# A change to a kernel

A Trainium2 kernel in raw Bass. Each change is traced through the code before it is run; then its result is given, and at the end why.

## The inputs

From the reference program:

~~~python
kernel_name = 'mk_macaron_d1_jaxref_r8_d968ab'
_drawn_inputs = setup_inputs
def setup_inputs(seed: int=0):
    np.random.seed(seed)
    _w = jnp.asarray
    def _L0_attn_setup():
        import jax, jax.numpy as jnp
        import numpy as np
        D_MODEL = 128
        N_HEADS = 4
        N_KV_HEADS = 2
        HEAD_DIM = D_MODEL // N_HEADS
        N_REP = N_HEADS // N_KV_HEADS
        EPS_RMS = 1e-06
        EPS_NORM = 1e-12
        def _rmsnorm(x, w):
            var = jnp.mean(jnp.square(x), axis=-1, keepdims=True)
            return x * jax.lax.rsqrt(var + EPS_RMS) * w
        def _l2norm(x):
            n = jnp.sqrt(jnp.sum(jnp.square(x), axis=-1, keepdims=True))
            return x / jnp.maximum(n, EPS_NORM)
        key = jax.random.key(seed)
        ks = jax.random.split(key, 8)
        B, L = (2, 512)
        s = 0.02
        return {'x': jax.random.normal(ks[0], (B, L, D_MODEL), dtype=jnp.float32), 'norm_w': jnp.ones((D_MODEL,), dtype=jnp.float32), 'Wq': jax.random.normal(ks[1], (D_MODEL, N_HEADS * HEAD_DIM), dtype=jnp.float32) * s, 'Wk': jax.random.normal(ks[2], (D_MODEL, N_KV_HEADS * HEAD_DIM), dtype=jnp.float32) * s, 'Wv': jax.random.normal(ks[3], (D_MODEL, N_KV_HEADS * HEAD_DIM), dtype=jnp.float32) * s, 'Wo': jax.random.normal(ks[4], (N_HEADS * HEAD_DIM, D_MODEL), dtype=jnp.float32) * s, 'gate': jnp.asarray(0.1, dtype=jnp.float32), 'log_temperature': jnp.asarray(np.log(10.0), dtype=jnp.float32)}
    _L0_attn_in = _L0_attn_setup()
    def _L0_ffn_setup():
        import jax, jax.numpy as jnp
        import numpy as np
        DIM = 128
        HIDDEN = 384
        SCALE = 1.0 / 127.0
        def _dequant(w_int, dtype):
            return w_int.astype(dtype) * jnp.asarray(SCALE, dtype)
        key = jax.random.key(seed)
        k_x, k_g, k_u, k_d = jax.random.split(key, 4)
        x = jax.random.normal(k_x, (4, 256, DIM), dtype=jnp.float32)
        w_gate = jax.random.randint(k_g, (HIDDEN, DIM), -127, 128, dtype=jnp.int32)
        w_up = jax.random.randint(k_u, (HIDDEN, DIM), -127, 128, dtype=jnp.int32)
        w_down = jax.random.randint(k_d, (DIM, HIDDEN), -127, 128, dtype=jnp.int32)
        return {'x': x, 'w_gate': w_gate, 'w_up': w_up, 'w_down': w_down}
    _L0_ffn_in = _L0_ffn_setup()
    _d = {'L0_attn_x': _L0_attn_in['x'], 'L0_attn_norm_w': _L0_attn_in['norm_w'], 'L0_attn_Wq': _L0_attn_in['Wq'], 'L0_attn_Wk': _L0_attn_in['Wk'], 'L0_attn_Wv': _L0_attn_in['Wv'], 'L0_attn_Wo': _L0_attn_in['Wo'], 'L0_attn_gate': _L0_attn_in['gate'], 'L0_attn_log_temperature': _L0_attn_in['log_temperature'], 'L0_ffn_w_gate': _L0_ffn_in['w_gate'], 'L0_ffn_w_up': _L0_ffn_in['w_up'], 'L0_ffn_w_down': _L0_ffn_in['w_down']}
    _x0 = _d['L0_attn_x']
    _d['L0_attn_x'] = jax.random.normal(jax.random.fold_in(jax.random.key(seed), 1), (8, 1024, 128), dtype=_x0.dtype)
    del _x0
    return _d
def setup_inputs(seed=0):
    import zlib
    import numpy as np
    out = dict(_drawn_inputs(seed))
    spreads = {'L0_attn_norm_w': (1.0, 0.6)}
    factors = {'L0_attn_Wq': 64.0, 'L0_attn_Wk': 64.0, 'L0_attn_Wv': 64.0, 'L0_attn_Wo': 64.0}
    for name, (base, spread) in spreads.items():
        noise = np.random.default_rng([zlib.crc32(name.encode()), seed]).standard_normal(out[name].shape)
        drawn = base * np.exp(spread * noise) if base else spread * noise
        out[name] = jnp.asarray(drawn.astype(out[name].dtype))
    for name, factor in factors.items():
        out[name] = (out[name] * factor).astype(out[name].dtype)
    return out
~~~

## The kernel

This version passes the check below. Parts that the changes do not touch are left out, as marked.

~~~python
import concourse.bass as bass
from concourse import mybir
from contextlib import ExitStack
dt = mybir.dt
ALU = mybir.AluOpType
ACT = mybir.ActivationFunctionType
AXX = mybir.AxisListType.X
def macaron_kernel(nc, x, norm_w, wq, wk, wv, wo, gate, log_temp, w_gate, w_up, w_down, out):
    f32, f16, bf16, i32 = dt.float32, dt.float16, dt.bfloat16, dt.int32
    P = 128
    B, L, D = x.shape
    HID = w_gate.shape[0]
    NJ = HID // P
    DQ, DK = wq.shape[1], wk.shape[1]
# ... lines 15 to 17 left out
    TPC = 4
    CH = TPC * P
    NT = B * L // P
    NC = NT // TPC
    TPB = L // P
    QCS = L // CH
    LN_EPS, RMS_EPS, L2_MIN = 1e-5, 1e-6, 1e-12
    QSCALE = 64.0
    HOT = 32.0
    MASKED = -3e38
    xt = x.rearrange("b l d -> (b l) d").rearrange("(t p) d -> p t d", p=P)
    ot = out.rearrange("b l d -> (b l) d").rearrange("(t p) d -> p t d", p=P)
    ctx = ExitStack()
    with ctx:
        def sb(name, shape, d=f32):
            return ctx.enter_context(nc.sbuf_tensor(name, shape, d))
        def sem(name):
            return ctx.enter_context(nc.semaphore(name))
        X = sb("X", [P, NT, D])
        ident16 = sb("ident16", [P, P], f16)
        ident32 = sb("ident32", [P, P])
        causal = sb("causal", [P, P], bf16)
        ones32 = sb("ones32", [P, HD])
        eps_ln = sb("eps_ln", [P, TPC])
        eps_rms = sb("eps_rms", [P, TPC])
        one = sb("one", [P, TPC])
        minus = sb("minus", [P, TPC])
        nhalf = sb("nhalf", [P, TPC])
        w_int = sb("w_int", [P, 3 * NJ, P], i32)
        w_flt = sb("w_flt", [P, 3 * NJ, P])
        w_nat = sb("w_nat", [P, 2, 3 * NJ, P], f16)
        WT = sb("WT", [P, 2, 3 * NJ, P], f16)
        qkvo = sb("qkvo", [P, DQ + 2 * DK + D])
        QKVO = sb("QKVO", [P, 2, DQ + 2 * DK + D], f16)
        NQKV = DQ + 2 * DK
# ... lines 53 to 55 left out
        pw = sb("pw", [P, 4])
        ipw = sb("ipw", [P, 4])
# ... lines 58 to 61 left out
        k_silu = sb("k_silu", [P, 1])
        k_isilu = sb("k_isilu", [P, 1])
        k_ffn = sb("k_ffn", [P, 1])
        k_lim = sb("k_lim", [P, 1])
        k_exp = sb("k_exp", [P, 1])
        k_wo = sb("k_wo", [P, 1])
        gate_t = sb("gate_t", [P, 1])
# ... lines 69 to 79 stand in the diff
        H = [sb(f"H{i}", [P, NJ, CH]) for i in range(2)]
        HH = [sb(f"HH{i}", [P, NJ - NW, CH], f16) for i in range(2)]
# ... lines 82 to 102 left out
        PVS = sb("PVS", [P, 2, CH])
        RD = sb("RD", [P, CH])
# ... lines 105 to 107 left out
        ON = sb("ON", [P, CH])
        OH = sb("OH", [P, CH], f16)
        OL = sb("OL", [P, CH], f16)
        ps = ctx.enter_context(nc.psum_tensor("ps", [P, 8, CH], f32))
        bank = [ps[:, 2 * i:2 * i + 2, :] for i in range(4)]
        G, U = ps[:, 0:NJ, :], ps[:, NJ:2 * NJ, :]
        XP = bank[3][:, 0, :]
        DN = bank[3][:, 1, :].rearrange("p (t d) -> p t d", t=TPC)
        SCORES = bank[0:2]
        PVD = bank[2][:, :, :]
# ... lines 118 to 136 stand in the diff
            return w_bank[r].bitcast(f16).rearrange("p (j n) -> p j n", n=P)[:, 0:hi - lo, :]
# ... lines 138 to 146 left out
        def pipeline(eng, ops, early=(), after={}, end=0):
            lo, hi = min(o for o, _ in ops), max(o for o, _ in ops)
            first = 2 - lo
            last = NC - hi - end
            first += (last - first) % 2
            def step(k, c):
                for off, op in ops:
                    if 0 <= k + off < NC and (op, k + off) not in early:
                        op(k + off, c + off)
            def single(i):
                step(i, i)
                if i in after:
                    after[i]()
            for i in range(-hi, first):
                single(i)
            with eng.Fori(0, (last - first) // 2) as it:
                for u in range(2):
                    step(first + u, it * 2 + (first + u))
            for i in range(last, NC - lo):
                single(i)
        def tiles(c):
            return X[:, bass.ds(c * TPC, TPC), :] if not isinstance(c, int) else \
                X[:, c * TPC:(c + 1) * TPC, :]
# ... lines 170 to 173 left out
        def o_norm(e, m, first=False):
            e.wait_ge(a_pvc, 2 * m + 2)
            if not first:
                e.wait_ge(a_ol, m)
# ... lines 178 to 212 stand in the diff
                e.wait_ge(s_up, g + 1)
                if k >= 2 or ph:
                    e.wait_ge(s_dn, g - 1)
                e.scalar_tensor_tensor(H[k % 2][:, :, :], SG[:, :, :], k_isilu[:, 0:1], U,
                                       ALU.mult, ALU.mult).then_inc(s_h, 1)
            def residual(k, c):
# ... lines 219 to 288 stand in the diff
                if k >= 1 or ph:
                    e.wait_ge(s_h, g)
                e.activation(SG[:, :, :], G, ACT.Silu, scale=k_silu[:, 0:1]).then_inc(s_silu, 1)
            def h_hi(k, c):
# ... lines 293 to 322 stand in the diff
                    for a, (wp, xp) in enumerate(passes):
                        i = e.matmul(out[:, j, :], WT[:, wp, w * NJ + j, :], XT[k % 2][:, xp, :],
                                     start=a == 0, stop=a == len(passes) - 1)
# ... lines 326 to 332 stand in the diff
                    e.wait_ge(s_wt, 1)
                    if low:
                        e.wait_ge(s_wtl, 2)
                if ph and k == 0:
                    e.wait_ge(a_exp, 2 * NG * B)
                products(k, 0, G).then_inc(s_gate, 1)
            def up(k, c):
# ... lines 340 to 345 left out
                if ph and k == 0:
                    e.wait_ge(a_pvc, 4 * B)
                products(k, 1, U).then_inc(s_up, 1)
            def down(k, c):
                g = c + NC * ph
                e.wait_ge(s_hl, g + 1)
                if k >= 1 or ph:
                    e.wait_ge(s_res, g)
# ... lines 354 to 361 stand in the diff
                    for t in range(TPC):
                        e.matmul(DN[:, t, :],
# ... lines 364 to 366 left out
                for j in range(NW):
                    for t in range(TPC):
                        i = e.matmul(DN[:, t, :], H[k % 2][:, j, t * P:(t + 1) * P], WD[:, j, :],
# ... lines 370 to 387 stand in the diff
                    i_ = e.matmul(dst[:, t * P:(t + 1) * P], o_[:, t * P:(t + 1) * P],
                                  QKVO[:, wp, NQKV:], start=a == 0, stop=a == 2)
            return i_
# ... lines 391 to 402 left out
        def bank_uses(shift):
# ... lines 404 to 413 left out
            USE = {}
# ... lines 415 to 429 left out
            def await_read(e, k, b, u):
                n, s, v = USE[k, u]
                e.wait_ge(s, at_batch(s, k, b, v))
# ... lines 433 to 436 left out
        def att_pe(e, shift, first_half=None):
# ... lines 438 to 476 left out
            def use(k, b, u):
# ... lines 478 to 495 left out
                elif u[0] == "m":
# ... lines 497 to 503 left out
                    if kb == half:
                        i_ = e.matmul(dst[:, t * P:(t + 1) * P], causal[:, :], ident16[:, :],
# ... lines 506 to 513 stand in the diff
                e.wait_ge(s_silu, NC)
# ... lines 515 to 528 left out
            def step(k, b):
                for g in range(NG):
# ... lines 531 to 536 left out
                    weigh(k, b, g)
# ... lines 538 to 552 stand in the diff
                n = width(g)
                G = b * NG + g
                for hp in range(2):
# ... lines 556 to 558 left out
                    e.activation(PT[g % 2][:, 2 * hp:2 * hp + 2, 0:n], SCORES[hp][:, :, 0:n], ACT.Exp,
                                 scale=k_exp[:, 0:1]).then_inc(a_exp, 1)
            def x_hi(m, half):
                e.wait_ge(a_xn, m + 1)
                if m is not half:
                    e.wait_ge(d_x[half], (m - half) * 8)
                e.activation(AS[half][:, 0, :, :], AN[half][:, :, :], ACT.Copy).then_inc(a_xh, 1)
# ... lines 566 to 589 left out
            if first is not None:
# ... lines 591 to 593 left out
                elif what == "qkv_out":
                    qkv_out(0, half, None, None, half)
                else:
# ... lines 597 to 603 stand in the diff
                    if g == 0 and k >= 1:
# ... lines 605 to 612 left out
                        o_hi(e, b * 2 - 1)
# ... lines 614 to 620 stand in the diff
                                x_hi(2 + half, half)
# ... lines 622 to 631 left out
        def att_pool(e, first=None):
# ... lines 633 to 650 left out
            def x_lo(m, half):
                e.wait_ge(a_xh, m + 1)
                e.tensor_tensor(AS[half][:, 1, :, :], AN[half][:, :, :], AS[half][:, 0, :, :],
                                ALU.subtract).then_inc(a_xl, 1)
# ... lines 655 to 670 left out
            def step(k, b):
                m0 = 2 * (b + 1)
                nxt = k + 1 < B
                later = k + 2 < B
                if later:
                    rstds(m0 + 2, 0)
# ... lines 677 to 684 stand in the diff
                    stack_lo(m0, 0)
                    stack_lo(m0 + 1, 1)
                o_lo(e, b * 2)
# ... lines 688 to 695 stand in the diff
                if not (isinstance(m, int) and m < 2):
                    e.wait_ge(a_coef, 5 * m - 5)
                if not (isinstance(m, int) and m < 1):
                    e.wait_ge(a_stat, 2 * m)
                for t in range(TPC):
                    i = e.bn_stats(abns[:, t, :], tile(c, t))
                i.then_inc(a_stat, 1)
                e.wait_ge(a_stat, 2 * m + 1)
                e.memset(bridge[:, :], 0.0)
                for t in range(TPC):
                    i = e.bn_aggr(AMV[half][:, t, :], abns[:, t, :])
                i.then_inc(a_stat, 1)
            def normalise(m, c, half, part=(0, TPC)):
# ... lines 709 to 800 left out
            def step(k, b):
                m0 = (b + 1) * 2
                nxt = k + 1 < B
                later = k + 2 < B
                if later:
                    stats(m0 + 2, m0 + 2, 0)
# ... lines 807 to 813 stand in the diff
                    sums(m0, 0)
# ... lines 815 to 828 left out
                if later:
                    normalise(m0 + 2, m0 + 2, 0)
                    normalise(m0 + 3, m0 + 3, 1)
# ... lines 832 to 838 stand in the diff
                    add_norm(m0 + 3, m0 + 3, 1)
# ... lines 840 to 842 left out
        def is_hot(e):
            e.wait_ge(s_hot, 1)
            return e.value_load(hotflag[0:1, 0:1], min_val=0, max_val=1)
        def by_heat(e, att, hot, rest=lambda: None):
            with e.If(hot < 1):
                att(e, False)
                rest()
# ... lines 850 to 855 stand in the diff
                e.wait_ge(a_cp, 2 * m - 2)
            e.dma_start(AXT[m % 2].rearrange("p s (t n) -> p (s t) n", n=P),
                        AS[m % 2].rearrange("p s t n -> p (s t) n"), transpose=True)\
                .then_inc(d_x[m % 2], 16)
        def turn(e, shift):
# ... lines 861 to 881 left out
        def _(e):
            e.dma_start(X[:, 0:TPC, :], xt[:, 0:TPC, :]).then_inc(s_xin[0], 16)
            e.dma_start(w_int[:, 0:NJ, :], w_gate.rearrange("(j p) d -> p j d", p=P)).then_inc(s_w, 16)
            e.dma_start(w_int[:, NJ:2 * NJ, :], w_up.rearrange("(j p) d -> p j d", p=P))\
                .then_inc(s_w, 16)
# ... lines 887 to 905 stand in the diff
            e.memset(ident32[:, :], 0.0)
# ... lines 907 to 918 left out
            for m in (ident16, ident32):
                e.affine_select(out=m[:, :], in_=m[:, :], compare_op=ALU.not_equal, fill=1.0, base=0,
# ... lines 921 to 937 stand in the diff
        def _(e):
            e.dma_start(qkvo[:, 0:DQ], wq).then_inc(s_wo_in, 16)
            e.dma_start(qkvo[:, DQ:DQ + DK], wk).then_inc(s_wo_in, 16)
            e.dma_start(qkvo[:, DQ + DK:NQKV], wv).then_inc(s_wo_in, 16)
            e.dma_start(qkvo[:, NQKV:], wo).then_inc(s_wo_in, 16)
            e.dma_start(normw[:, :], norm_w.rearrange("(p a) -> p a", a=1)).then_inc(s_wo_in, 16)
            e.dma_start(gate_t[:, :], bass.AP(gate.tensor, 0, on_all)).then_inc(s_wo_in, 16)
# ... lines 945 to 968 stand in the diff
            def link(i):
# ... lines 970 to 976 stand in the diff
                            ALU.max, apply_absolute_value=True)
# ... lines 978 to 983 left out
            e.tensor_reduce(colmax[:, 3:4], qkvo[:, NQKV:], AXX, ALU.max, apply_absolute_value=True)\
# ... lines 985 to 990 stand in the diff
            link(e.tensor_scalar(m4[:, 2:3].bitcast(i32), m4[:, 1:2].bitcast(i32), 0x7f800000, None,
                                 ALU.bitwise_and))
# ... lines 993 to 1052 stand in the diff
            e.wait_ge(s_wprep, 1)
            e.matmul(bank[0][0:4, 0, 0:P], colmax[:, 0:4], ident32[:, :], is_transpose=True,
                     start=True, stop=True)
            e.matmul(bank[0][0:1, 1, 0:P], colmax[:, 4:5], ident32[:, :], is_transpose=True,
                     start=True, stop=True).then_inc(s_wpe, 1)
# ... lines 1058 to 1079 stand in the diff
            with e.If(low < 1):
# ... lines 1081 to 1085 left out
def kernel(**inputs):
# ... lines 1087 to 1091 left out
    for name in _INS:
# ... lines 1093 to 1096 left out
        args.append(nc.dram_tensor(f"in_{name}", a.shape, mybir.dt.from_np(a.dtype),
                                   kind="ExternalInput").ap())
    shape = arrays["in_L0_attn_x"].shape
    args.append(nc.dram_tensor("result", shape, mybir.dt.float32, kind="ExternalOutput").ap())
# ... lines 1101 to 1103 left out
~~~

## The check

Each version is built for the chip and then run in the instruction-level simulator with its race detector on. The run must end, and the outputs must be finite and agree with the reference within bounds. A version can fail by a data race, a semaphore race, a deadlock, NaN or inf, wrong values, a read of memory that it has not written, or a refusal by the build. The simulator fills memory that was never written with NaN and refuses most reads of bytes that still belong to an earlier tile. The race detector takes semaphore waits and drains, with what follows from them, as order. Queue order serves between TensorE's matmuls and transposes, except in the row-tile case below; on another engine it does not order a compute instruction's write after an earlier compute instruction's read, whatever the distance. It also counts as data races, when nothing orders them, two engines on one PSUM bank and 32-partition quadrant, reads included; two matmuls from different row tiles of one tiling mode into one bank and quadrant; and two Pool instructions in which different Q7 cores both read or both write the same 16 partitions, the cores being counted from each operand's start partition. A wait on an engine's compute instruction covers its earlier compute instructions. Most reads of SBUF or PSUM bytes last written under another tensor's name are refused, padding included.

## Change 1, to the kernel above

~~~diff
--- before.py
+++ after.py
@@ -69,11 +69,13 @@
         lt_t = sb("lt_t", [P, 1])
         bns = sb("bns", [P, TPC, 6])
         MV = [sb(f"MV{i}", [P, TPC, 2]) for i in range(2)]
-        RS = [sb(f"RS{i}", [P, TPC]) for i in range(2)]
-        NM = [sb(f"NM{i}", [P, TPC]) for i in range(2)]
-        NB = [sb(f"NB{i}", [P, TPC]) for i in range(2)]
+        NE = 6
+        RS, NM, NB = [[sb(f"{n}{i}", [P, TPC]) for i in range(2 + NE)] for n in ("RS", "NM", "NB")]
         XN = [sb(f"XN{i}", [P, TPC, P]) for i in range(2)]
         XT = [sb(f"XT{i}", [P, 2, CH], f16) for i in range(2)]
+        w_words = w_int.rearrange("p j n -> p (j n)")
+        XS = [w_words[:, i * CH:(i + 1) * CH].bitcast(f16).rearrange("p (s t n) -> p s t n", s=2, t=TPC)
+              for i in range(2)]
         NW = 1
         WD = sb("WD", [P, NW, P])
         SG = sb("SG", [P, NJ, CH])
@@ -118,19 +120,20 @@
         MB = [bank[3][:, i, :] for i in range(2)]
         w_bank = [bank[2][:, 0, :], bank[2][:, 1, :], bank[3][:, 1, :], bank[1][:, 1, :]]
         w_parts = [(0, 2 * NJ), (2 * NJ, 3 * NJ), (3 * NJ, 3 * NJ + 8), (3 * NJ + 8, 6 * NJ)]
-        s_xin = [sem(f"s_xin{i}") for i in range(2)]
+        loads = [(0, 1), (1, 2), (2, 4), (4, 8), (8, 12), (12, 16)]
+        s_xin = [sem(f"s_xin{i}") for i in range(len(loads))]
         s_low, s_wtl = sem("s_low"), sem("s_wtl")
         (s_w, s_wo_in, s_one, s_wready, s_wprep, s_wt, s_wpe, s_kact, s_const, s_hot) = [sem("s_" + n) for n in (
             "w", "wo_in", "one", "wready", "wprep", "wt", "wpe", "kact", "const", "hot")]
-        (s_stat, s_rstd, s_xn, s_xp, s_xh, s_xl, s_gate, s_up, s_silu, s_h, s_hh, s_hl, s_dn,
+        (s_stat, s_rstd, s_xn, s_xh, s_xl, s_gate, s_up, s_silu, s_h, s_hh, s_hl, s_dn,
          s_res, s_out, s_wd) = [sem("s_" + n) for n in (
-            "stat", "rstd", "xn", "xp", "xh", "xl", "gate", "up", "silu", "h", "hh", "hl", "dn",
+            "stat", "rstd", "xn", "xh", "xl", "gate", "up", "silu", "h", "hh", "hl", "dn",
             "res", "out", "wd")]
         (a_stat, a_rstd, a_coef, a_xn, a_y, a_xh, a_xl, a_sq, a_ss, a_inv, a_qn, a_hi, a_h2, a_lo, a_full,
          a_free, a_cp, a_s, a_exp, a_pv, a_pvc, a_rd, a_on, a_oh, a_ol, a_mx, a_last) = [sem("a_" + n) for n in (
             "stat", "rstd", "coef", "xn", "y", "xh", "xl", "sq", "ss", "inv", "qn", "hi", "h2", "lo",
             "full", "free", "cp", "s", "exp", "pv", "pvc", "rd", "on", "oh", "ol", "mx", "last")]
-        d_x, d_t, d_u = [[sem(f"{n}{i}") for i in range(2)] for n in ("d_x", "d_t", "d_u")]
+        d_f, d_x, d_t, d_u = [[sem(f"{n}{i}") for i in range(2)] for n in ("d_f", "d_x", "d_t", "d_u")]
         w16 = WT[:, :, :, :].rearrange("p s j n -> p (s j) n")
         def w_part(r):
             lo, hi = w_parts[r]
@@ -178,35 +181,59 @@
             e.reciprocal(RD[:, :], PVS[:, 1, :]).then_inc(a_rd, 1)
             e.wait_ge(a_rd, m + 1)
             e.tensor_tensor(ON[:, :], PVS[:, 0, :], RD[:, :], ALU.mult).then_inc(a_on, 1)
+        def last_reciprocal(e, half):
+            m = 2 * B - 1
+            cols = slice(half * CH // 2, (half + 1) * CH // 2)
+            e.wait_ge(a_pvc, 2 * m + 2)
+            e.wait_ge(a_ol, m)
+            i = e.reciprocal(RD[:, cols], PVS[:, 1, cols])
+            if half:
+                i.then_inc(a_rd, 1)
+                e.wait_ge(a_rd, m + 1)
+                e.tensor_tensor(ON[:, :], PVS[:, 0, :], RD[:, :], ALU.mult).then_inc(a_on, 1)
         def o_hi(e, m):
             e.wait_ge(a_on, m + 1)
             e.activation(OH[:, :], ON[:, :], ACT.Copy).then_inc(a_oh, 1)
         def o_lo(e, m):
             e.wait_ge(a_oh, m + 1)
             e.tensor_tensor(OL[:, :], ON[:, :], OH[:, :], ALU.subtract).then_inc(a_ol, 1)
-        def ffn_dve(e, ph, when=None, after={}, end=0):
+        def slot(k):
+            return 2 + k if k < NE else k % 2
+        def loaded(e, c):
+            for i, (lo, hi) in enumerate(loads):
+                if lo <= c < hi:
+                    e.wait_ge(s_xin[i], 16)
+        def ffn_dve(e, ph, only=None, after={}, end=0):
             def stats(k, c):
-                if ph == 0:
-                    e.wait_ge(s_xin[k % 2], (c - k % 2) * 8 + 16)
+                if ph == 0 and isinstance(c, int):
+                    loaded(e, c)
                 g = c + NC * ph
                 if k >= 1 or ph:
-                    e.wait_ge(s_stat, 2 * g)
+                    e.wait_ge(s_stat, 3 * g - 1)
                 for t in range(TPC):
                     i = e.bn_stats(bns[:, t, :], tile(c, t))
                 i.then_inc(s_stat, 1)
             def sums_there(k, c):
-                g = c + NC * ph
-                e.wait_ge(s_stat, 2 * g + 1)
-                if k >= 2 or ph:
-                    e.wait_ge(s_rstd, 4 * g - 4)
+                e.wait_ge(s_stat, 3 * (c + NC * ph) + 1)
             def aggregate(k, c):
                 for t in range(TPC):
                     i = e.bn_aggr(MV[k % 2][:, t, :], bns[:, t, :])
                 i.then_inc(s_stat, 1)
-            def x_lo(k, c):
-                e.wait_ge(s_xh, c + NC * ph + 1)
-                e.tensor_tensor(XT[k % 2][:, 1, :], XP, XT[k % 2][:, 0, :], ALU.subtract)\
-                    .then_inc(s_xl, 1)
+            def scaled(k, c):
+                g = c + NC * ph
+                e.wait_ge(s_stat, 3 * g + 2)
+                if ph and k < NE + 2:
+                    e.wait_ge(s_xn, NC)
+                elif k >= NE + 2:
+                    e.wait_ge(s_xn, g - 1)
+                e.tensor_scalar(NM[slot(k)][:, :], MV[k % 2][:, :, 0], -1.0, None, ALU.mult)
+                e.tensor_scalar(RS[slot(k)][:, :], MV[k % 2][:, :, 1], LN_EPS, None, ALU.add)\
+                    .then_inc(s_stat, 1)
+            def moments(k, c):
+                stats(k, c)
+                sums_there(k, c)
+                aggregate(k, c)
+                scaled(k, c)
             def hidden(k, c):
                 g = c + NC * ph
                 e.wait_ge(s_silu, g + 1)
@@ -219,70 +246,75 @@
                 e.wait_ge(s_dn, c + NC * ph + 1)
                 e.scalar_tensor_tensor(tiles(c), DN, k_ffn[:, 0:1], tiles(c),
                                        ALU.mult, ALU.add).then_inc(s_res, 1)
-            def last_o_norm(k, c):
-                if ph and k == 0:
-                    o_norm(e, 2 * B - 1)
             def last_wo_out(k, c):
-                if ph and k == 0:
+                if ph and k == 1:
                     e.wait_ge(a_last, 1)
-                    e.scalar_tensor_tensor(tiles(2 * B - 1), DN, k_wo[:, 0:1], tiles(2 * B - 1),
-                                           ALU.mult, ALU.add).then_inc(a_last, 1)
-            stages = (stats, sums_there, aggregate)
-            early = [[(op, 0) for op in stages], [(op, 1) for op in stages], [(x_lo, 0)]]
+                    e.scalar_tensor_tensor(tiles(2 * B - 1), XP.rearrange("p (t d) -> p t d", t=TPC),
+                                           k_wo[:, 0:1], tiles(2 * B - 1), ALU.mult, ALU.add)\
+                        .then_inc(a_last, 1)
+            if only is not None:
+                ops = dict(stats=stats, sums_there=sums_there, aggregate=aggregate, scaled=scaled,
+                           moments=moments, hidden=hidden)
+                for name, c in only:
+                    ops[name](c, c)
+                return
+            early = [(op, c) for c in range(NE if ph else 2)
+                     for op in (stats, sums_there, aggregate, scaled)]
             if ph:
-                early = [[(op, c) for c in range(4) for op in stages], [(x_lo, 0)]]
-            if when is not None:
-                for op, c in early[when]:
-                    op(c, c)
-                return
-            early = sum(early, [])
-            pipeline(e, [(0, hidden), (2, x_lo), (1, last_o_norm), (5, stats), (5, sums_there),
-                         (0, last_wo_out), (-1, residual), (5, aggregate)],
+                early += [(hidden, 0)]
+            pipeline(e, [(0, hidden), (6, stats), (6, sums_there), (0, last_wo_out), (-1, residual),
+                         (6, aggregate), (6, scaled)],
                      early, after, end)
-        def ffn_pool(e, ph, when=None, after={}, end=0):
+        def ffn_pool(e, ph, only=None, after={}, end=0):
             def rstd(k, c):
                 g = c + NC * ph
-                e.wait_ge(s_stat, 2 * g + 2)
-                if k >= 2 or ph:
-                    e.wait_ge(s_xn, g - 1)
-                e.tensor_tensor(RS[k % 2][:, :], MV[k % 2][:, :, 1], eps_ln[:, :], ALU.add)\
+                e.wait_ge(s_stat, 3 * g + 3)
+                e.tensor_tensor(RS[slot(k)][:, :], RS[slot(k)][:, :], nhalf[:, 0:TPC], ALU.pow)\
                     .then_inc(s_rstd, 1)
-                e.tensor_tensor(NM[k % 2][:, :], MV[k % 2][:, :, 0], minus[:, :], ALU.mult)\
+                e.wait_ge(s_rstd, 2 * g + 1)
+                e.tensor_tensor(NB[slot(k)][:, :], NM[slot(k)][:, :], RS[slot(k)][:, :], ALU.mult)\
                     .then_inc(s_rstd, 1)
-                e.wait_ge(s_rstd, 4 * g + 2)
-                e.tensor_tensor(RS[k % 2][:, :], RS[k % 2][:, :], nhalf[:, 0:TPC], ALU.pow)\
-                    .then_inc(s_rstd, 1)
-                e.wait_ge(s_rstd, 4 * g + 3)
-                e.tensor_tensor(NB[k % 2][:, :], NM[k % 2][:, :], RS[k % 2][:, :], ALU.mult)\
-                    .then_inc(s_rstd, 1)
+            def x_hi(k, c):
+                g = c + NC * ph
+                e.wait_ge(s_xn, g + 1)
+                e.wait_ge(d_f[k % 2], (g - k % 2) * 8)
+                e.tensor_copy(XS[k % 2][:, 0, :, :], XN[k % 2][:, :, :]).then_inc(s_xh, 1)
+            def x_lo(k, c):
+                e.wait_ge(s_xh, c + NC * ph + 1)
+                e.tensor_tensor(XS[k % 2][:, 1, :, :], XN[k % 2][:, :, :], XS[k % 2][:, 0, :, :],
+                                ALU.subtract).then_inc(s_xl, 1)
             def h_lo(k, c):
                 e.wait_ge(s_hh, c + NC * ph + 1)
                 e.tensor_tensor(HL[k % 2][:, :, :], H[k % 2][:, NW:, :], HH[k % 2][:, :, :],
                                 ALU.subtract).then_inc(s_hl, 1)
-            early = [[(rstd, 0), (rstd, 1)]]
+            def last_o_lo(k, c):
+                if ph and k == 1:
+                    o_lo(e, 2 * B - 1)
+            if only is not None:
+                ops = dict(rstd=rstd, x_hi=x_hi, x_lo=x_lo)
+                for name, c in only:
+                    ops[name](c, c)
+                return
+            early = [(rstd, 0), (x_lo, 0), (rstd, 1), (x_lo, 1)]
             if ph:
-                early += [[(rstd, 2), (rstd, 3)]]
-            if when is not None:
-                for op, c in early[when]:
-                    op(c, c)
-                return
-            pipeline(e, [(4, rstd), (0, h_lo)], sum(early, []), after, end)
-        def ffn_act(e, ph, when=None, after={}, end=0, project_out=None):
+                early = [(rstd, c) for c in range(NE)] + [(x_lo, c) for c in range(3)]
+            pipeline(e, [(0, last_o_lo), (3, x_lo), (5, rstd), (0, h_lo)], early, after, end)
+        def ffn_act(e, ph, only=None, after={}, end=0, project_out=None):
             def normalise(k, c):
                 g = c + NC * ph
-                e.wait_ge(s_rstd, 4 * g + 4)
+                e.wait_ge(s_rstd, 2 * g + 2)
                 if k >= 2 or ph:
-                    e.wait_ge(s_xp, g - 1)
+                    e.wait_ge(s_xl, g - 1)
                 for t in range(TPC):
                     i = e.activation(XN[k % 2][:, t, :], tile(c, t), ACT.Identity,
-                                     bias=NB[k % 2][:, t:t + 1], scale=RS[k % 2][:, t:t + 1])
+                                     bias=NB[slot(k)][:, t:t + 1], scale=RS[slot(k)][:, t:t + 1])
                 i.then_inc(s_xn, 1)
             def x_hi(k, c):
                 g = c + NC * ph
-                e.wait_ge(s_xp, g + 1)
+                e.wait_ge(s_xn, g + 1)
                 if k >= 2 or ph:
-                    e.wait_ge(s_up, g - 1)
-                e.activation(XT[k % 2][:, 0, :], XP, ACT.Copy).then_inc(s_xh, 1)
+                    e.wait_ge(d_f[k % 2], (g - k % 2) * 8)
+                e.activation(XS[k % 2][:, 0, :, :], XN[k % 2][:, :, :], ACT.Copy).then_inc(s_xh, 1)
             def silu(k, c):
                 g = c + NC * ph
                 e.wait_ge(s_gate, g + 1)
@@ -293,30 +325,23 @@
                 e.wait_ge(s_h, c + NC * ph + 1)
                 e.activation(HH[k % 2][:, :, :], H[k % 2][:, NW:, :], ACT.Copy).then_inc(s_hh, 1)
             def last_o_hi(k, c):
-                if ph and k == 0:
+                if ph and k == 1:
                     o_hi(e, 2 * B - 1)
             def first_out(k, c):
                 if ph == 0 and k == NC - 1:
                     project_out()
-            early = [(normalise, 0), (x_hi, 0)]
+            if only is not None:
+                ops = dict(normalise=normalise, x_hi=x_hi, silu=silu)
+                for name, c in only:
+                    ops[name](c, c)
+                return
+            early = [(normalise, 0), (normalise, 1), (x_hi, 0), (x_hi, 1), (silu, 0)]
             if ph:
-                early = [(normalise, 0), (normalise, 1), (x_hi, 0), (normalise, 2)]
-            if when is not None:
-                op, c = early[when]
-                op(c, c)
-                return
-            pipeline(e, [(0, silu), (2, x_hi), (0, last_o_hi), (3, normalise), (0, first_out),
+                early += [(normalise, 2), (normalise, 3), (x_hi, 2)]
+            pipeline(e, [(0, silu), (0, last_o_hi), (3, x_hi), (4, normalise), (0, first_out),
                          (0, h_hi)],
                      early, after, end)
-        def ffn_pe(e, ph, low, when=None, after={}):
-            def x_t(k, c):
-                g = c + NC * ph
-                e.wait_ge(s_xn, g + 1)
-                if k >= 1 or ph:
-                    e.wait_ge(s_xl, g)
-                for t in range(TPC):
-                    i = e.transpose(XP[:, t * P:(t + 1) * P], XN[k % 2][:, t, :], ident32[:, :])
-                i.then_inc(s_xp, 1)
+        def ffn_pe(e, ph, low, only=None, after={}):
             def products(k, w, out):
                 passes = [(0, 0), (0, 1)] + [(1, 0)] * low
                 for j in range(NJ):
@@ -326,7 +351,7 @@
                 return i
             def gate_(k, c):
                 g = c + NC * ph
-                e.wait_ge(s_xl, g + 1)
+                e.wait_ge(d_f[k % 2], (g - k % 2) * 8 + 16)
                 if k >= 1 or ph:
                     e.wait_ge(s_silu, g)
                 if ph == 0 and k == 0:
@@ -354,8 +379,6 @@
                 if ph == 0 and k == 0:
                     e.wait_ge(s_wt, 2)
                     e.wait_ge(s_wd, 1)
-                if ph and k == 0:
-                    e.wait_ge(a_last, 2)
                 passes = [(hp, wp, j) for hp, wp in [(0, 0), (1, 0)] + [(0, 1)] * low
                           for j in range(NW, NJ)]
                 for a, (hp, wp, j) in enumerate(passes):
@@ -370,18 +393,16 @@
                                      start=False, stop=j == NW - 1, skip_group_check=True)
                 i.then_inc(s_dn, 1)
             def last_wo(k, c):
-                if ph and k == 0:
+                if ph and k == 1:
                     e.wait_ge(a_ol, 2 * B)
-                    project(e, DN.rearrange("p t d -> p (t d)")).then_inc(a_last, 1)
-            early = [(x_t, 0)]
-            if ph:
-                early += [(x_t, 1)]
-            if when is not None:
-                op, c = early[when]
-                op(c, c)
+                    project(e, XP).then_inc(a_last, 1)
+            if only is not None:
+                ops = dict(gate=gate_)
+                for name, c in only:
+                    ops[name](c, c)
                 return
-            pipeline(e, [(1, gate_), (-1, down), (1, up), (0, last_wo), (3, x_t)], early,
-                     after)
+            early = [] if ph else [(gate_, 0)]
+            pipeline(e, [(1, gate_), (-1, down), (0, last_wo), (1, up)], early, after)
         def project(e, dst):
             for t in range(TPC):
                 for a, (o_, wp) in enumerate([(OH, 0), (OL, 0), (OH, 1)]):
@@ -506,8 +527,6 @@
                                       start=False, stop=True, skip_group_check=True)
                 else:
                     e.wait_ge(a_ol, rb * 2 + u[1] + 1)
-                    if (k, u) == (B - 1, ("wo", 0)):
-                        e.wait_ge(s_xl, NC + 1)
                     i_ = project(e, dst)
                 i_.then_inc(a_full, 1)
             if first_half is not None:
@@ -538,15 +557,11 @@
                     if k == 0 and g == 0:
                         for u in late:
                             use(None, None, u)
-                    if k == B - 1 and g == 6:
-                        await_read(e, B - 2, B - 2, ("wo", 0))
-                        ffn_pe(e, 1, 0, 0)
                     for u in uses_in(k, g):
                         use(k, b, u)
             drive(e, step, B, 1, 3)
             for i in (1, 0):
                 await_read(e, B - 1, B - 1, ("wo", i))
-            ffn_pe(e, 1, 0, 1)
         def att_act(e, shift, first=None):
             _, await_full, await_read, _, _, _ = bank_uses(shift)
             def exps(k, b, g):
@@ -597,7 +612,7 @@
                     stack_hi(half, half)
                 return
             exps(0, 0, 0)
-            HEAD = {5: 0, 6: 1, 7: 2, 9: 3}
+            HEAD = {5: 0, 6: 1, 8: 2, 10: 3}
             def step(k, b):
                 m0 = 2 * (b + 1)
                 for g in range(NG):
@@ -614,7 +629,7 @@
                     if g == 8:
                         o_hi(e, b * 2)
                     if k == B - 1 and g in HEAD:
-                        ffn_act(e, 1, HEAD[g])
+                        ffn_act(e, 1, [("normalise", HEAD[g])])
                     if k + 1 < B:
                         if k == 0 and g == 1:
                             for half in range(2):
@@ -677,8 +692,8 @@
                 if k >= 1:
                     o_lo(e, b * 2 - 1)
                 if not nxt:
-                    ffn_pool(e, 1, 0)
-                    ffn_pool(e, 1, 1)
+                    ffn_pool(e, 1, [("rstd", 0), ("rstd", 1), ("x_hi", 0), ("x_lo", 0), ("rstd", 2),
+                                    ("x_hi", 1), ("x_lo", 1), ("rstd", 3)])
                 if later:
                     rstds(m0 + 3, 1)
                 if nxt:
@@ -688,8 +703,9 @@
                 if later:
                     x_lo(m0 + 2, 0)
                     x_lo(m0 + 3, 1)
+                if not nxt:
+                    ffn_pool(e, 1, [("x_hi", 2), ("x_lo", 2), ("rstd", 4), ("rstd", 5)])
             drive(e, step, B, 1, 3)
-            o_lo(e, B * 2 - 1)
         def att_dve(e, shift, first=None):
             _, await_full, await_read, _, _, _ = bank_uses(shift)
             def stats(m, c, half):
@@ -807,7 +823,7 @@
                 if k >= 1:
                     o_norm(e, b * 2 - 1)
                 if not nxt:
-                    ffn_dve(e, 1, 0)
+                    ffn_dve(e, 1, [("moments", c) for c in range(4)])
                 if later:
                     stats(m0 + 3, m0 + 3, 1)
                 if nxt:
@@ -832,7 +848,7 @@
                 if nxt:
                     rows(m0, k, b, 0)
                 if not nxt:
-                    ffn_dve(e, 1, 1)
+                    ffn_dve(e, 1, [("moments", c) for c in range(4, NE)])
                 wo_out(k, b, ("wo", 0), b * 2)
                 if later:
                     add_norm(m0 + 2, m0 + 2, 0)
@@ -850,6 +866,14 @@
             with e.Else():
                 att(e, True)
                 rest()
+        def turn_ffn(e, ph, c):
+            g = c + NC * ph
+            e.wait_ge(s_xl, g + 1)
+            if g >= 2:
+                e.wait_ge(s_up, g - 1)
+            e.dma_start(XT[c % 2].rearrange("p s (t n) -> p (s t) n", n=P),
+                        XS[c % 2].rearrange("p s t n -> p (s t) n"), transpose=True)\
+                .then_inc(d_f[c % 2], 16)
         def turn_x(e, m):
             e.wait_ge(a_xl, m + 1)
             if m >= 2:
@@ -887,19 +911,25 @@
             e.dma_start(w_int[:, 2 * NJ:3 * NJ, :], w_down.rearrange("d (j p) -> d j p", p=P))\
                 .then_inc(s_w, 16)
             e.dma_start(X[:, TPC:2 * TPC, :], xt[:, TPC:2 * TPC, :]).then_inc(s_xin[1], 16)
-            for c in range(2, NC):
-                e.wait_ge(s_xin[c % 2], (c // 2) * 16)
-                e.dma_start(X[:, c * TPC:(c + 1) * TPC, :], xt[:, c * TPC:(c + 1) * TPC, :])\
-                    .then_inc(s_xin[c % 2], 16)
+            for i, (lo, hi) in enumerate(loads[2:]):
+                e.dma_start(X[:, lo * TPC:hi * TPC, :], xt[:, lo * TPC:hi * TPC, :]).then_inc(s_xin[2 + i], 16)
             hot = is_hot(e)
+            for c in range(NC):
+                turn_ffn(e, 0, c)
             for half in range(2):
                 turn_x(e, half)
-            by_heat(e, turn, hot)
-            for c in range(NC):
+            def store(c):
                 e.wait_ge(s_res, NC + c + 1)
                 e.dma_start(ot[:, c * TPC:(c + 1) * TPC, :], X[:, c * TPC:(c + 1) * TPC, :])\
                     .then_inc(s_out, 16)
-            e.wait_ge(s_out, NC * 16)
+            def finish():
+                for c in range(NC + 4):
+                    if c < NC:
+                        turn_ffn(e, 1, c)
+                    if c >= 4:
+                        store(c - 4)
+                e.wait_ge(s_out, NC * 16)
+            by_heat(e, turn, hot, finish)
         @block.gpsimd
         def _(e):
             e.memset(ident16[:, :], 0.0)
@@ -921,17 +951,19 @@
                                 pattern=[[-1, P]], channel_multiplier=1)
             e.affine_select(out=causal[:, :], in_=causal[:, :], compare_op=ALU.is_ge, fill=MASKED,
                             base=0, pattern=[[1, P]], channel_multiplier=-1).then_inc(s_const, 1)
-            ffn_pool(e, 0, 0)
-            e.wait_ge(s_wt, 2)
-            e.wait_ge(s_wtl, 2)
-            e.tensor_tensor(WD[:, :, :], WT[:, 0, 2 * NJ:2 * NJ + NW, :], WT[:, 1, 2 * NJ:2 * NJ + NW, :],
-                            ALU.add).then_inc(s_wd, 1)
-            ffn_pool(e, 0, None, {NC - 8: lambda: att_pool(e, ("rstds_a", 0)),
-                                  NC - 7: lambda: att_pool(e, ("rstds_b", 0)),
-                                  NC - 6: lambda: att_pool(e, ("rstds_a", 1)),
-                                  NC - 5: lambda: att_pool(e, ("rstds_b", 1)),
-                                  NC - 3: lambda: att_pool(e, ("x_lo", 0)),
-                                  NC - 2: lambda: att_pool(e, ("x_lo", 1))}, 4)
+            ffn_pool(e, 0, [("rstd", 0), ("x_lo", 0), ("rstd", 1), ("x_lo", 1)])
+            def down_weights():
+                e.wait_ge(s_wt, 2)
+                e.wait_ge(s_wtl, 2)
+                e.tensor_tensor(WD[:, :, :], WT[:, 0, 2 * NJ:2 * NJ + NW, :],
+                                WT[:, 1, 2 * NJ:2 * NJ + NW, :], ALU.add).then_inc(s_wd, 1)
+            ffn_pool(e, 0, None, {-3: down_weights,
+                                  8: lambda: att_pool(e, ("rstds_a", 0)),
+                                  9: lambda: att_pool(e, ("rstds_b", 0)),
+                                  10: lambda: att_pool(e, ("rstds_a", 1)),
+                                  11: lambda: att_pool(e, ("rstds_b", 1)),
+                                  12: lambda: att_pool(e, ("x_lo", 0)),
+                                  13: lambda: att_pool(e, ("x_lo", 1))}, 3)
             att_pool(e)
             ffn_pool(e, 1)
         @block.scalar
@@ -945,24 +977,30 @@
             e.dma_start(lt_t[:, :], bass.AP(log_temp.tensor, 0, on_all)).then_inc(s_wo_in, 16)
             e.wait_ge(s_wo_in, 7 * 16)
             e.activation(k_exp[:, :], lt_t[:, :], ACT.Exp).then_inc(s_kact, 1)
-            ffn_act(e, 0, 0)
+            ffn_act(e, 0, [("normalise", 0)])
             e.activation(warm[:, :], lt_t[:, :], ACT.Silu)
             hot = is_hot(e)
-            ffn_act(e, 0, 1)
+            e.wait_ge(s_wprep, 1)
+            ffn_act(e, 0, [("x_hi", 0)])
             for r in range(2):
                 e.wait_ge(s_wpe, 3 + r)
                 lo, hi = w_parts[r]
                 e.activation(w16[:, lo:hi, :], w_part(r), ACT.Copy).then_inc(s_wt, 1)
+            ffn_act(e, 0, [("normalise", 1), ("x_hi", 1)])
             e.wait_ge(s_wready, 1)
-            ffn_act(e, 0, None, {NC - 4: lambda: att_act(e, False, ("x_hi", 0)),
-                                 NC - 2: lambda: att_act(e, False, ("x_hi", 1)),
+            ffn_act(e, 0, [("silu", 0)])
+            ffn_act(e, 0, None, {11: lambda: att_act(e, False, ("x_hi", 0)),
+                                 13: lambda: att_act(e, False, ("x_hi", 1)),
                                  NC - 1: lambda: att_act(e, False, ("qkv_out", 1))},
-                    1, lambda: att_act(e, False, ("qkv_out", 0)))
+                    2, lambda: att_act(e, False, ("qkv_out", 0)))
             att_act(e, False, ("stack_hi", 0))
             e.activation(warm[:, :], lt_t[:, :], ACT.Exp)
             att_act(e, False, ("stack_hi", 1))
             e.wait_ge(s_wready, 2)
-            by_heat(e, att_act, hot, lambda: ffn_act(e, 1))
+            def finish():
+                ffn_act(e, 1, [("silu", 0)])
+                ffn_act(e, 1)
+            by_heat(e, att_act, hot, finish)
         @block.vector
         def _(e):
             n = [0]
@@ -970,7 +1008,7 @@
                 n[0] += 1
                 i.then_inc(s_one, 1)
                 e.wait_ge(s_one, n[0])
-            ffn_dve(e, 0, 0)
+            ffn_dve(e, 0, [("moments", 0)])
             e.wait_ge(s_w, 3 * 16)
             link(e.tensor_copy(w_flt[:, :, :], w_int[:, :, :]))
             e.tensor_reduce(colmax[:, 0:1], w_flt[:, 0:2 * NJ, :].rearrange("p a b -> p (a b)"), AXX,
@@ -985,6 +1023,7 @@
                 .then_inc(s_wprep, 1)
             e.wait_ge(s_kact, 1)
             e.tensor_scalar(hotflag[:, :], k_exp[0:1, 0:1], HOT, None, ALU.is_gt).then_inc(s_hot, 1)
+            ffn_dve(e, 0, [("stats", 1)])
             e.wait_ge(s_wpe, 1)
             link(e.tensor_reduce(m4[:, 0:1], bank[0][0:4, 0, 0:P], AXX, ALU.max))
             link(e.tensor_scalar(m4[:, 1:2], m4[:, 0:1], 1e-30, None, ALU.max))
@@ -993,60 +1032,64 @@
             e.tensor_scalar(m4[:, 3:4], m4[:, 2:3], 2.0, None, ALU.mult).then_inc(s_wprep, 1)
             link(e.tensor_reduce(lo1[:, :], bank[0][0:1, 1, 0:P], AXX, ALU.max))
             e.tensor_scalar(loflag[:, :], lo1[:, :], 2048.0, None, ALU.is_gt).then_inc(s_low, 1)
-            ffn_dve(e, 0, 1)
             e.wait_ge(s_wpe, 2)
             link(e.tensor_copy(pw[:, :], bank[1][:, 0, 0:4]))
             link(e.tensor_scalar(ipw[:, :].bitcast(i32), pw[:, :].bitcast(i32), -1.0,
                                  float(0x7f000000), ALU.mult, ALU.add))
+            def k_values():
+                link(e.tensor_scalar(k_silu[:, :], pw[:, 0:1], 1.0 / 127.0, None, ALU.mult))
+                link(e.reciprocal(k_isilu[:, :], k_silu[:, :]))
+                link(e.tensor_scalar(k_ffn[:, :], k_silu[:, :], k_silu[:, 0:1], 0.5 / 127.0, ALU.mult,
+                                     ALU.mult))
+                e.tensor_scalar(k_ffn[:, :], k_ffn[:, :], pw[:, 1:2], None, ALU.mult).then_inc(s_wready, 1)
             cuts = [(0, 2 * NJ), (2 * NJ, 3 * NJ)]
             for c, (lo, hi) in enumerate(cuts):
                 i = e.tensor_scalar(w_nat[:, 0, lo:hi, :], w_flt[:, lo:hi, :], ipw[:, c:c + 1], None, ALU.mult)
             i.then_inc(s_wprep, 1)
-            ffn_dve(e, 0, 2)
+            ffn_dve(e, 0, [("sums_there", 1), ("aggregate", 1), ("scaled", 1)])
+            k_values()
             e.wait_ge(s_wprep, 3)
             for c, (lo, hi) in enumerate(cuts):
                 i = e.scalar_tensor_tensor(w_nat[:, 1, lo:hi, :], w_flt[:, lo:hi, :], ipw[:, c:c + 1],
                                            w_nat[:, 0, lo:hi, :], ALU.mult, ALU.subtract)
             i.then_inc(s_wprep, 1)
-            link(e.tensor_scalar(k_silu[:, :], pw[:, 0:1], 1.0 / 127.0, None, ALU.mult))
-            link(e.reciprocal(k_isilu[:, :], k_silu[:, :]))
-            link(e.tensor_scalar(k_ffn[:, :], k_silu[:, :], k_silu[:, 0:1], 0.5 / 127.0, ALU.mult,
-                                 ALU.mult))
-            e.tensor_scalar(k_ffn[:, :], k_ffn[:, :], pw[:, 1:2], None, ALU.mult).then_inc(s_wready, 1)
-            for r in range(2, 4):
-                e.wait_ge(s_wpe, 3 + r)
-                lo, hi = w_parts[r]
-                e.tensor_copy(w16[:, lo:hi, :], w_part(r)).then_inc(s_wtl, 1)
-            e.wait_ge(s_wready, 1)
-            def attention_weights():
+            def low_parts():
+                for r in range(2, 4):
+                    e.wait_ge(s_wpe, 3 + r)
+                    lo, hi = w_parts[r]
+                    e.tensor_copy(w16[:, lo:hi, :], w_part(r)).then_inc(s_wtl, 1)
+                e.wait_ge(s_wready, 1)
+            def weights_scaled():
                 e.wait_ge(s_hot, 1)
-                link(e.tensor_scalar(qkvo[:, 0:NQKV], qkvo[:, 0:NQKV], ipw[:, 2:3], None, ALU.mult))
+                e.tensor_scalar(qkvo[:, 0:NQKV], qkvo[:, 0:NQKV], ipw[:, 2:3], None, ALU.mult)
                 link(e.tensor_scalar(qkvo[:, NQKV:], qkvo[:, NQKV:], ipw[:, 3:4], None, ALU.mult))
                 link(e.tensor_copy(QKVO[:, 0, :], qkvo[:, :]))
-                link(e.tensor_tensor(QKVO[:, 1, :], qkvo[:, :], QKVO[:, 0, :], ALU.subtract))
+            def weights_low():
+                e.tensor_tensor(QKVO[:, 1, :], qkvo[:, :], QKVO[:, 0, :], ALU.subtract)
                 link(e.tensor_scalar(k_lim[:, :], ipw[:, 2:3], ipw[:, 2:3], None, ALU.mult))
-                link(e.tensor_scalar(k_lim[:, :], k_lim[:, :], (L2_MIN / QSCALE) ** 2, 1e-37, ALU.mult,
-                                     ALU.max))
-                link(e.tensor_scalar(k_wo[:, :], gate_t[:, :], pw[:, 2:3], pw[:, 3:4], ALU.mult, ALU.mult))
+            def weights_factors():
+                e.tensor_scalar(k_wo[:, :], gate_t[:, :], pw[:, 2:3], pw[:, 3:4], ALU.mult, ALU.mult)
+                e.tensor_scalar(k_lim[:, :], k_lim[:, :], (L2_MIN / QSCALE) ** 2, 1e-37, ALU.mult, ALU.max)
                 e.tensor_scalar(k_exp[:, :], k_exp[:, :], 1.0 / (QSCALE * QSCALE), None, ALU.mult)\
                     .then_inc(s_wready, 1)
+                e.wait_ge(s_wready, 2)
             def first_rows(*stage):
                 return lambda: att_dve(e, False, stage)
-            flags = []
-            def weights_and_flag():
-                attention_weights()
-                flags.append(is_hot(e))
-            ffn_dve(e, 0, None, {-1: weights_and_flag,
-                                 NC - 9: first_rows("stats", 0),
-                                 NC - 8: first_rows("stats", 1),
-                                 NC - 6: first_rows("normalise", 0, (0, 2)),
-                                 NC - 5: first_rows("normalise", 0, (2, TPC)),
-                                 NC - 4: first_rows("normalise", 1, (0, 2)),
-                                 NC - 3: first_rows("normalise", 1, (2, TPC)),
-                                 NC - 1: lambda: att_dve(e, False, "units")}, 4)
+            ffn_dve(e, 0, None, {-4: low_parts, 0: weights_scaled, 1: weights_low, 2: weights_factors,
+                                 6: first_rows("stats", 0),
+                                 7: first_rows("stats", 1),
+                                 10: first_rows("normalise", 0),
+                                 12: first_rows("normalise", 1),
+                                 NC - 1: lambda: att_dve(e, False, "units")}, 5)
             for half in range(2):
                 first_rows("add_norm", half)()
-            by_heat(e, att_dve, flags[0], lambda: ffn_dve(e, 1))
+            hot = is_hot(e)
+            def finish():
+                last_reciprocal(e, 0)
+                ffn_dve(e, 1, [("hidden", 0)])
+                last_reciprocal(e, 1)
+                ffn_dve(e, 1)
+            by_heat(e, att_dve, hot, finish)
         @block.tensor
         def _(e):
             e.wait_ge(s_const, 2)
@@ -1058,22 +1101,27 @@
             e.wait_ge(s_wprep, 2)
             e.matmul(bank[1][:, 0, 0:4], m4[:, 3:4].to_broadcast([4, P]), ident32[0:4, 0:4],
                      start=True, stop=True).then_inc(s_wpe, 1)
-            ffn_pe(e, 0, 0, 0)
             hot = is_hot(e)
             e.wait_ge(s_low, 1)
             low = e.value_load(loflag[0:1, 0:1], min_val=0, max_val=1)
             blocks = [(s, j) for s in range(2) for j in range(3 * NJ)]
-            for r in range(4):
-                if r in (0, 2):
+            def turn_weights(parts):
+                for r in parts:
                     e.wait_ge(s_wprep, 3 + r // 2)
-                dst = w_bank[r].bitcast(f16)
-                for a, (s, j) in enumerate(blocks[slice(*w_parts[r])]):
-                    i = e.transpose(dst[:, a * P:(a + 1) * P], w_nat[:, s, j, :], ident16[:, :])
-                i.then_inc(s_wpe, 1)
+                    dst = w_bank[r].bitcast(f16)
+                    for a, (s, j) in enumerate(blocks[slice(*w_parts[r])]):
+                        i = e.transpose(dst[:, a * P:(a + 1) * P], w_nat[:, s, j, :], ident16[:, :])
+                    i.then_inc(s_wpe, 1)
+            turn_weights((0, 1))
             def first_projection(half):
                 e.wait_ge(s_wready, 2)
                 att_pe(e, False, half)
             def program(has_low):
+                if has_low:
+                    turn_weights((2, 3))
+                ffn_pe(e, 0, has_low, [("gate", 0)])
+                if not has_low:
+                    turn_weights((2, 3))
                 ffn_pe(e, 0, has_low, None, {NC - 2: lambda: first_projection(0),
                                              NC - 1: lambda: first_projection(1)})
                 by_heat(e, att_pe, hot, lambda: ffn_pe(e, 1, has_low))
~~~

### Trace

**Step 1. The diff, hunk by hunk.**
- Buffers: `RS, NM, NB` grow to 8 slots. `XS` is two f16 views of `w_int`.
- Semaphores: `s_xin` becomes six, one per load. `s_xp` goes and `d_f` is added.
- `last_reciprocal`, `slot` and `loaded` are new. DVE gains `scaled`, so `s_stat` counts 3 per chunk and `s_rstd` 2 per chunk. DVE offsets become -1..6.
- Pool: `rstd` shrinks. `x_hi`, `x_lo` and `last_o_lo` are added, with offsets 0..5.
- ACT: `x_hi` writes `XS`, with offsets 0..4.
- PE: `x_t` and its `s_xp` are removed, so offsets become -1..1. `gate_` waits on `d_f`. The last projection moves from `DN` to `XP`.
- Attention: some `ffn_pe` calls leave `att_pe`. The early calls on the other engines are renamed by op and chunk.
- SP: `turn_ffn` transposes `XS` into `XT`, loads are grouped, and stores are interleaved in `finish`.
- Heads: Pool, ACT, DVE and PE preambles are reordered, with new `after` keys and `end` values. PE keeps the keys `NC - 2` and `NC - 1`.

**Step 2. Sizes.** x is (8, 1024, 128), so `NT` = 8192/128 = 64 and `NC` = 64/4 = 16. `w_int` has 9*128 = 1152 words per partition. `XS` uses 2*512 = 1024 of them, and 512 words are 1024 f16 = 2*4*128, so the shape fits.

**Step 3. Is `w_int` free when `XS` is first written?** DVE reads it in `link(e.tensor_copy(w_flt...))`, which is waited on before the `s_wprep` increment. ACT runs `e.wait_ge(s_wprep, 1)` before `x_hi` 0. The name is still `w_int`. Pool's `x_lo` follows `s_xh`. The order is closed by that `s_wprep` wait.

**Step 4. `s_stat` arithmetic.** Chunk g gives stats 3g+1, aggregate 3g+2 and scaled 3g+3.
- `stats` waits 3g-1, which is aggregate g-1 and the last reader of `bns`.
- `sums_there` waits 3g+1, so scaled g-1 and everything before it is done. `MV[k%2]` is therefore free of scaled g-2.
- Pool waits 3g+3, then `s_rstd` 2g+1 for the pow. ACT waits 2g+2.

These counts agree.

**Step 5. Are slots reused too early?** `slot` gives 2..7 for k = 0..5, then k%2. Chunk 6 takes slot 0, 7 takes slot 1, and 8 takes slot 0 after `s_xn` >= 7, which is normalise 6. Chunk 9 waits for 8. In phase 1, k < 8 waits `s_xn` >= 16. Pool's `NB` write is behind scaled through `s_stat`, so the slots hold.

**Step 6. Loads inside a runtime loop.** `if ph == 0 and isinstance(c, int)` skips the wait for a loop index. For DVE in phase 0: lo = -1, hi = 6, first = 3, last = 16-6-5 = 5. The loop covers i = 3, 4, so stats 9 and 10 fall in it. Both lie in load (8, 12), whose semaphore was waited on by stats 8 at i = 2. Stats 12 runs at i = 6 as a single. No gap here.

**Step 7. The transpose path.** `turn_ffn` waits `s_xl` >= g+1 and, for g >= 2, `s_up` >= g-1. That is up(g-2), the last reader of `XT[c%2]`. `gate_` waits `(g - k%2)*8 + 16`: 16 for g = 0, 16 for g = 1 on the other semaphore, 32 for g = 2. `x_hi` waits for the previous full count before rewriting `XS`. The transposes all issue from SP, and the Trainium skill's DMA page warns of two transposing streams, so one stream is sound here. It is closed by `.then_inc(d_f[c % 2], 16)` with those full-count waits.

**Step 8. Do the `after` keys still fall on unrolled trips?** In `pipeline`, only `single(i)` runs `after[i]`. Singles are `range(-hi, first)` and `range(last, NC - lo)`. The loop body calls `step` and never looks at `after`.
- DVE phase 0: singles -6..2 and 5..16. Keys -4, 0, 1, 2, 6, 7, 10, 12, 15 are all inside.
- Pool phase 0: first = 2, last = 16-5-3 = 8. Singles -5..1 and 8..15. Keys -3 and 8..13 are inside.
- ACT phase 0: first = 2, last = 16-4-2 = 10. Singles -4..1 and 10..15. Keys 11, 13, 15 are inside.
- PE phase 0: the list is `[(1, gate_), (-1, down), (0, last_wo), (1, up)]`, so lo = -1 and hi = 1. `end` is not passed and stays 0. first = 3, last = 16-1-0 = 15, and (15-3)%2 = 0. The loop makes 6 trips, i = 3..14. Singles are -1..2 and 15..16.

PE's keys are `NC - 2` = 14 and `NC - 1` = 15. Key 14 lies in the loop, so `first_projection(0)` is never emitted.

Before the change `(3, x_t)` made hi = 3, last = 13 and the loop 3..12, so 14 was a single. Removing `x_t` moved the boundary.

**Step 9. What the missing call takes with it.** `first_projection(0)` calls `att_pe(e, False, 0)`, whose uses end in `i_.then_inc(a_full, 1)`. Only `first_projection(1)` runs, at 15. The body of `if first_half is not None:` is left out, but its argument selects a half, and both halves were called in the passing code.

The consumers are still emitted: `qkv_out(0, half, ...)` on ACT for both halves, and DVE's "units". `bank_uses` is not changed, so the expected `a_full` numbers still count both halves. `a_full` is now short by half 0's uses for the rest of the run.

**Step 10. How does the shortage show?** Increments from half 1 may let an early wait for half 0 pass, so ACT might read stale PSUM values. Those are old matmul results, finite and earlier in PE order. The waits for half 1's numbers then need increments that only later PE uses could give.

Those later uses need stacked operands from `stack_hi`, their transposes and the exponentials, which come after `qkv_out(1)` on ACT. PE waits for ACT or SP, and ACT waits on `a_full`. The exact lines of `await_full` and `use` are left out, so a race flagged before the stall is not excluded.

**Step 11. Remaining places.** Phase 1 on PE passes no `after`. Putting the last projection into `XP` leaves `DN` free for down(0). `last_wo` waits `a_ol` >= 2B, which Pool supplies through `last_o_lo` at k = 1. The phase 1 early lists match the calls made in `att_pool`, `att_act`, `att_dve` and the `finish` functions. None of this comes before the fault of step 8.

**Step 12. Weighing.** The dropped `after[14]` is certain on every schedule, since it is decided while the kernel is being written out. The likeliest first symptom is waiting on `a_full` for ever near the start of attention. A race or wrong stale data is the lesser possibility, because the final counts can never be reached. The forecast is a deadlock.

Verdict before the run: it deadlocks (chance of passing: 4 in 100).

### Result

The version read memory that it had not written, or went out of bounds.

~~~text
RuntimeError: Attempt to read data for psum tensor ps (id: 1) accessed memory that's uninitialized
~~~

## Trying a fix

Step 8 found it: PE key `NC - 2` = 14 falls in the runtime loop 3..14, so `first_projection(0)` is dropped. Its unwritten part of `ps` is likely what the message names, since phase 0 no longer writes `XP`. The repair must make trip 14 a single.

~~~diff
--- before.py
+++ after.py
@@ -342,5 +342,5 @@
                          (0, h_hi)],
                      early, after, end)
-        def ffn_pe(e, ph, low, only=None, after={}):
+        def ffn_pe(e, ph, low, only=None, after={}, end=0):
             def products(k, w, out):
                 passes = [(0, 0), (0, 1)] + [(1, 0)] * low
@@ -403,5 +403,5 @@
                 return
             early = [] if ph else [(gate_, 0)]
-            pipeline(e, [(1, gate_), (-1, down), (0, last_wo), (1, up)], early, after)
+            pipeline(e, [(1, gate_), (-1, down), (0, last_wo), (1, up)], early, after, end)
         def project(e, dst):
             for t in range(TPC):
@@ -1124,5 +1124,5 @@
                     turn_weights((2, 3))
                 ffn_pe(e, 0, has_low, None, {NC - 2: lambda: first_projection(0),
-                                             NC - 1: lambda: first_projection(1)})
+                                             NC - 1: lambda: first_projection(1)}, 1)
                 by_heat(e, att_pe, hot, lambda: ffn_pe(e, 1, has_low))
             with e.If(low < 1):
~~~

With `end` = 1, `last` is 14 and `first` becomes 4, so the loop covers 4..13 and 14 to 16 are singles. Both projections are emitted at their former places, after gate 15 and up 15. The `a_full` counts are whole again. Phase 1 is unchanged. The other engines' keys all lie on singles. The remaining risk is a second fault in the reordered heads or the last projection, hidden so far; a pass is likelier. Chance of passing: 80 in 100.

The patched version failed with a semaphore race.

~~~text
SemaphoreRace: Activation (I-2284) increments semaphore 121:s_xh from 19 to 20 and is not ordered after Pool (I-1023)'s wait for it >= 19, which can be met by Pool (I-1021) (incremented it to 19) and also by this update: on hardware the wait may pass after either.
~~~

### A second try, on top of the first

The first fault is gone: the uninitialized read no longer shows, and a fault it hid does. `s_xh` ends phase 0 at 16. Pool's early `x_hi` 0 to 2 raise it to 19, then ACT's `x_hi` 3 to 20. Pool's `x_lo` 2 waits for 19. ACT's `x_hi` 3 waits only for its own `s_xn` and for `d_f[1]` >= 144, which is the transpose of chunk 1; nothing places it after Pool's `x_hi` 2. Its increment could stand in for that one, letting `x_lo` read `XS[0]` too soon. Change 1 split `x_hi` between two engines. At the handover ACT must wait for Pool's third increment: `s_xh` >= 19. The reverse handover, ACT to Pool at 16, follows Pool's own wait in `x_lo` 15, so it needs nothing.

~~~diff
--- before.py
+++ after.py
@@ -315,4 +315,6 @@
                 if k >= 2 or ph:
                     e.wait_ge(d_f[k % 2], (g - k % 2) * 8)
+                if ph and k == 3:
+                    e.wait_ge(s_xh, g)
                 e.activation(XS[k % 2][:, 0, :, :], XN[k % 2][:, :, :], ACT.Copy).then_inc(s_xh, 1)
             def silu(k, c):
~~~

For k = 3 in phase 1, g is 19, so ACT's increment to 20 comes after the one that Pool's wait counted, and only Pool can supply 17 to 19. Later ACT increments follow in order. No cycle arises: Pool's `x_hi` 2 needs `normalise` 2 and an SP transpose, both earlier, and `normalise` 4 already waits for `x_lo` 2. Another hidden race in phase 1 remains possible, but the other counters checked have one incrementing engine or an ordered handover. Chance of passing: 80 in 100.

The patched version passed the check.

The last run passes, so the two patches together satisfy the check; neither the wait alone nor the patched version on a chip was run. The patch cures both faults: trip 14 becomes a single, and ACT's first copy after the handover follows Pool's third. It gives up one loop pair, now unrolled, and any overlap of ACT's `x_hi` 3 with Pool's `x_hi` 2. Waiting on `s_xl` >= 19 would also serve.

## Why change 1 failed

The rule comes from `pipeline`: `after[i]` runs in `single(i)` alone, so a hook keyed to a trip of the `Fori` body is lost without a complaint. Before the change, `(3, x_t)` held `last` at 13 and so protected key 14.

The second fault follows from how a wait for at least a count is met. An increment that it did not count is safe when ordered after the wait, or after the increments that it counted. Before the change ACT alone incremented `s_xh`, so its own order gave that.

A chip would be harmed (not run). By the code the projection is absent, and by the Trainium skill's PSUM page data persists from earlier kernels, so a read there returns leftovers; a stall is also possible.

The trace in hindsight. Step 8 found the dropped call. Step 10 went wrong on the symptom: it took a stale read to return "old matmul results, finite", and Step 12 ranked a stall first. That assumed every bank had been written. Listing writers by bank would have shown the likely gap: the diff deletes `e.transpose(XP[:, t * P:(t + 1) * P], ...)`, the only printed phase 0 writer of bank 6 before the projections, and the check refuses most unwritten reads. The message names neither the bank nor the reader, and the lines that give each projection its banks are left out, so bank 6 is inferred.

Steps 7 and 11 passed over the second fault, which the run of the first patch showed. Step 7 checked the waits of `x_hi` for buffer reuse, and Step 11 matched the early lists to their calls. Neither asked which engine performs each `s_xh` increment. Listing these by chunk, Pool for 0 to 2 of phase 1 and ACT from 3, shows a handover without a wait. The patched version supplies it.

To carry over. When a change removes or shifts a stage of a software pipeline, recompute which trips remain unrolled and check every hook keyed to a trip number. If a hook is lost, list the remaining writers of each bank its readers use before naming the symptom. When a stage is split between two engines that increment one semaphore, check that the second one's first increment is ordered after the earlier waits on that semaphore, or after the increments that those waits count.
